# A change to a kernel

A Trainium2 kernel in raw Bass. Each change is traced through the code before it is run; then its result is given, and at the end why.

## The inputs

From the reference program:

~~~python
kernel_name = 'mk_lm_tower_d1_tok_ids1024_r4_bc5884'
~~~

The reference program's inputs, by name, type and shape:

~~~text
x: int32 [128, 128]
L0_tok_weights: float32 [1026, 256]
L0_attn_in_proj_weight: float32 [768, 256]
L0_attn_in_proj_bias: float32 [768]
L0_attn_out_proj_weight: float32 [256, 256]
L0_attn_out_proj_bias: float32 [256]
L0_ffn_router_w: float32 [256, 8]
L0_ffn_w_gate: float32 [8, 256, 128]
L0_ffn_w_up: float32 [8, 256, 128]
L0_ffn_w_down: float32 [8, 128, 256]
L0_ffn_ws_gate: float32 [256, 256]
L0_ffn_ws_up: float32 [256, 256]
L0_ffn_ws_down: float32 [256, 256]
~~~

## The kernel

This version passes the check below. Parts that the changes do not touch are left out, as marked.

~~~python
from contextlib import ExitStack
import concourse.bass as bass
from concourse import mybir
import numpy as np
ALU = mybir.AluOpType
ACT = mybir.ActivationFunctionType
AX = mybir.AxisListType
F32 = mybir.dt.float32
F32R = mybir.dt.float32r
BF16 = mybir.dt.bfloat16
I32 = mybir.dt.int32
U32 = mybir.dt.uint32
P = 128
NB = 128
D = 256
K = D // P
H = 16
HD = D // H
SLOT = 32
QUADS = H // 4
E = 8
# ... lines 22 to 26 left out
NPOS = NB + 1
def even(n):
    return n + n % 2
OFFSET = [sum(even(i + 2) for i in range(b)) for b in range(NB + 1)]
ROWS = OFFSET[NB]
CT = 3
C = CT * P
NC = ROWS // C
assert NC * C == ROWS and NC % 2 == 0
GB = 8
NG = NB // GB
# ... lines 38 to 41 left out
C_ID, C_TRI, C_DIAG, C_IOTA, C_COL, C_OFF, C_HEAD = 0, 128, 192, 448, 576, 704, 832
C_KEEP, C_ALL = 448, 896
W_GU, W_DN, W_O, W_R, W_ALL = 0, 5120, 7680, 8192, 8208
# ... lines 45 to 71 left out
BATCHES = batches()
HOT = 96
EARLY = 9
READY = sum(OFFSET[b0] < C for _, b0, _ in BATCHES)
assert all(g < EARLY for g, b0, _ in BATCHES if OFFSET[b0] < C)
def tower(nc, x, table, consts, rows_of, w_qk, w_v, b_qk, b_v, b_o, w_ffn, out):
    ctx = ExitStack()
    with ctx:
        def sb(name, shape, dt=F32):
            return ctx.enter_context(nc.sbuf_tensor(name, shape, dt))
        def sem(name):
            return ctx.enter_context(nc.semaphore(name))
        biased_dram = nc.dram_tensor("biased_rows", (NPOS, D), F32, kind="Internal").ap()
        rows_dram = nc.dram_tensor("compact_rows", (ROWS, D), F32, kind="Internal").ap()
        psum = ctx.enter_context(nc.psum_tensor("psum", [P, 8, 512], F32))
        bank = [psum[:, i, :] for i in range(8)]
        den = psum[:, 0:4, :].rearrange("p q (h b) -> p (q h) b", b=NB)
# ... lines 89 to 95 left out
        ctxT = sb("ctxT", [P, K, ROWS])
        keep = sb("keep", [P, C_KEEP])
        pos_row = sb("pos_row", [P, NB], U32)
        rows_sb = sb("rows_sb", [P, CT * (NC + 1)], I32)
        table_idx = sb("table_idx", [P, 2, CT], U32)
        out_idx = sb("out_idx", [P, 2, WB], U32)
        vals = sb("vals", [P, NB + D])
        small = sb("small", [P, 192])
# ... lines 104 to 107 left out
        ctx_hi = sb("ctx_hi", [P, K, C], F32R)
        ctx_lo = sb("ctx_lo", [P, K, C], F32R)
        region = sb("region", [P, 10496])
        def part(base, at, *dims):
            n = int(np.prod(dims))
            v = base[:, at:at + n]
            if len(dims) == 1:
                return v
            names = "abcd"[:len(dims)]
            return v.rearrange(f"p ({' '.join(names)}) -> p {' '.join(names)}",
                               **{m: d for m, d in zip(names, dims)})
        ident = keep[:, C_ID:C_ID + P]
        tri = part(keep, C_TRI, E, E)
        diag = keep[0:H, C_DIAG:C_DIAG + D]
        count = vals[:, 0:NB]
        v = vals[:, NB:NB + D]
        ET = part(region, 0, H, P)
        rden = part(region, 2048, 2, H * GB)
        cv = part(region, 2304, 2, GB, D)
        ctxn = part(region, 6400, 2, GB, D)
# ... lines 128 to 130 left out
        t2b = part(region, 3328, 2, D)
        xnT = part(region, 3840, K, NPOS + 1)
        qT = part(region, 4100, QUADS, NPOS + 1)
        kT = part(region, 4620, QUADS, NPOS + 1)
        cst = part(region, 5140, C_ALL - C_KEEP)
        b_v_sb = part(region, 5588, D)
        b_o_sb = part(region, 5844, D)
        b_qk_sb = part(region, 6100, 2 * QUADS)
        Es = part(region, 6400, H, NPOS)
        w_v_sb = part(region, 8464, K, D)
        scan = part(region, 8976, 2, 2, NB // 2 + NB)
        x_sb = region[:, 9744:9744 + NB].bitcast(I32)
        pos = part(region, 9872, NB)
        valid = part(region, 10000, NB)
        Qd = part(region, 10128, QUADS, H)
        iota = cst[:, C_IOTA - C_KEEP:C_IOTA - C_KEEP + P]
        col = cst[:, C_COL - C_KEEP:C_COL - C_KEEP + NB]
        off = cst[:, C_OFF - C_KEEP:C_OFF - C_KEEP + NB]
        head_mask = cst[:, C_HEAD - C_KEEP:C_HEAD - C_KEEP + QUADS * H].rearrange("p (g h) -> p g h", g=QUADS)
        flat = ctxT[:, :, :].rearrange("p k r -> p (k r)")
        stage = flat[:, 0:W_ALL]
        onehot = flat[:, W_ALL:W_ALL + P * NB // 2].bitcast(BF16).rearrange("p (b q) -> p b q", b=NB)
# ... lines 153 to 161 stand in the diff
        mv = small[:, 18:24].rearrange("p (t s) -> p t s", s=2)
        rstd = small[:, 24:27]
        veps = small[:, 27:30]
        minus_half = small[:, 30:33]
        smax = small[:, 57:73]
        nmax = small[:, 73:89]
        qmax = small[0:H, 89:90]
# ... lines 169 to 174 stand in the diff
        lmax, lsum, lrec = small[:, 98:101], small[:, 101:104], small[:, 104:107]
        weight = small[:, 107:107 + 2 * CT * E].rearrange("p (b t e) -> p b t e", b=2, t=CT)
        den_more = small[:, 171:187]
        dcount = small[0:H, 155:171]
        Ed = small[0:H, 33:49]
        ones16 = small[0:H, 94:96]
        special = sb("special", [H, D + P + 2])
        Vb = region[0:H, 10192:10192 + D]
        cVb = special[:, 0:D]
        m129 = special[:, 0:D]
        E129 = special[:, D:D + P + 1]
        Vdiag = flat[0:H, W_ALL + P * NB // 2:W_ALL + P * NB // 2 + D]
        ETk = flat[0:H, W_ALL + P * NB // 2 + D:W_ALL + P * NB // 2 + D + P]
        ET129 = sb("ET129", [P, H])
        ld_table, ld_x, ld_const, ld_w, ld_bias, ld_stage, ld_rows = (
            sem(n) for n in ("ld_table", "ld_x", "ld_const", "ld_w", "ld_bias", "ld_stage", "ld_rows"))
        zeroed = sem("zeroed")
        dve_step = sem("dve_step")
        table_var, table_rstd, table_norm, table_biased = (
            sem(n) for n in ("table_var", "table_rstd", "table_norm", "table_biased"))
        biased_stored = sem("biased_stored")
        xnT_ps, xnT_sb, qk_ps, qk_sb, v_ps, v_sb = (
            sem(n) for n in ("xnT_ps", "xnT_sb", "qk_ps", "qk_sb", "v_ps", "v_sb"))
        qd_ready, score_ps, score_max, score_exp = (
            sem(n) for n in ("qd_ready", "score_ps", "score_max", "score_exp"))
        et_ps, et_sb = sem("et_ps"), sem("et_sb")
        pos_ready, hot_dve, hot_pool = sem("pos_ready"), sem("hot_dve"), sem("hot_pool")
        count_ps, count_sb, den_ps = sem("count_ps"), sem("count_sb"), sem("den_ps")
        special_sb = sem("special_sb")
        more_ps, more_sb = sem("more_ps"), sem("more_sb")
        split_act, split_dve, split_pool = sem("split_act"), sem("split_dve"), sem("split_pool")
# ... lines 206 to 212 stand in the diff
        bn_done, veps_done = sem("bn_done"), sem("veps_done")
        xn_done, xT_ps, xhi_done, xlo_done = sem("xn_done"), sem("xT_ps"), sem("xhi_done"), sem("xlo_done")
        router_ps, lmax_done, tanh_done, weight_done = (
            sem("router_ps"), sem("lmax_done"), sem("tanh_done"), sem("weight_done"))
        r_step, r_order = sem("r_step"), sem("r_order")
        gate_done, up_done, silu_done, hid_done = sem("gate_done"), sem("up_done"), sem("silu_done"), sem("hid_done")
        hhi_done, hlo_done, down_done, acc_done, acc_half = (
            sem("hhi_done"), sem("hlo_done"), sem("down_done"), sem("acc_done"), sem("acc_half"))
        passed = sem("passed")
        filled = sem("filled")
        idx_done, gidx_done = sem("idx_done"), sem("gidx_done")
        emb_in, stored_a, stored_b, gathered, gath_free = (
            [sem(f"{n}{i}") for i in range(2)] for n in ("emb_in", "stored_a", "stored_b", "gathered", "gath_free"))
        stored = (stored_a, stored_a, stored_b)
        def after(eng, s, value):
            if not (isinstance(value, int) and value <= 0):
                eng.wait_ge(s, value)
        def after_alone(eng, s, value):
            after(eng, s, value)
# ... lines 232 to 240 stand in the diff
                count[0] += 1
                ins.then_inc(s, 1)
                eng.wait_ge(s, count[0])
            return one
        block = ctx.enter_context(nc.Block())
# ... lines 246 to 253 left out
        def _(sp):
# ... lines 255 to 263 left out
            sp.dma_start(b_v_sb, b_v.to_broadcast([P, D])).then_inc(ld_bias, 16)
            sp.dma_start(b_o_sb, b_o.to_broadcast([P, D])).then_inc(ld_bias, 16)
            sp.dma_start(rows_sb[:, :], rows_of).then_inc(ld_rows, 16)
            sp.dma_start(stage, w_ffn).then_inc(ld_stage, 16)
            sp.wait_ge(ld_const, 32)
            sp.dma_start(rows_dram.rearrange("(p r) d -> p r d", p=P),
                         keep[:, 0:D].unsqueeze(1).to_broadcast([P, ROWS // P, D])).then_inc(filled, 16)
            sp.wait_ge(table_biased, 2)
            sp.dma_start(biased_dram[0:P, :], t2b[:, 0, :]).then_inc(biased_stored, 16)
            sp.dma_start(biased_dram[P:P + 1, :], t2b[0:1, 1, :]).then_inc(biased_stored, 16)
# ... lines 274 to 276 left out
            def store(c, par):
                for t0, t1 in ((0, 2), (2, CT)):
                    after(sp, acc_done, 15 * c + 12 + t1)
                    sp.dma_start(rows_dram[bass.ds(c * C + t0 * P, (t1 - t0) * P), :].rearrange("(t p) d -> p t d", p=P),
                                 acc[:, par, t0:t1]).then_inc(stored[t0][par], 16)
            def write_out(m, par, b0, n):
                after(sp, gathered[par], nth(m, par, 16 * WB) + 16 * n)
                sp.dma_start(out[:, bass.ds(b0, n), :], gath[:, par, 0:n, :]).then_inc(gath_free[par], 16)
# ... lines 285 to 298 left out
        def _(pe):
            mm = nc.tensor.matmul
# ... lines 301 to 339 left out
            for h in range(H):
                last = nc.tensor.transpose(bank[4 + h // 4][:, (h % 4) * P:(h % 4 + 1) * P], Es[:, h, 0:P], ident)
                if h % 4 == 3:
                    last.then_inc(et_ps, 1)
            nc.tensor.transpose(bank[1][0:H, 0:P], Es[:, :, P], ident).then_inc(et_ps, 1)
            pe.wait_ge(score_exp, 9)
            nc.tensor.transpose(bank[2][:, 0:H], E129[:, 0:P], ident[0:H, 0:H]).then_inc(et_ps, 1)
            pe.wait_ge(pos_ready, 1)
            pe.wait_ge(zeroed, 2)
            for b in range(NB):
                if b % GB == 0:
                    pe.wait_ge(hot_dve if b < HOT else hot_pool, (b % HOT) // GB + 1)
                last = mm(bank[3][:, b:b + 1], onehot[:, b, :], ones_bf, start=True, stop=True)
            last = mm(bank[3][0:H, 256:257], is129.to_broadcast([P, H]), ones_bf, start=True, stop=True)
            last.then_inc(count_ps, 1)
# ... lines 355 to 357 left out
            mm(bank[4][:, 0:H], ETk, dcount, start=True, stop=True).then_inc(more_ps, 1)
            for h in range(H):
                last = mm(den[:, h, :], ET[:, h, :], count, start=True, stop=True)
            last.then_inc(den_ps, 1)
# ... lines 362 to 368 stand in the diff
                    if b1 == NB:
                        pe.wait_ge(last_sb, 1)
                        o = OFFSET[NB] - OFFSET[b0]
                        last = mm(bank[6 + k][:, o - 2:o], m129[:, k * P:(k + 1) * P], ones16, start=True, stop=True)
# ... lines 373 to 402 stand in the diff
            def split3(o, lhs, rhs, start, stop):
                mm(o, lhs[0], rhs[0], start=start, stop=False)
# ... lines 405 to 411 stand in the diff
                elif i == 1:
                    after(pe, r_step, c)
                elif i in (2, 3, 4):
                    after(pe, h2_done, 3 * c + i - 1)
                else:
                    after(pe, xlo_done, 3 * c + i - 4)
            def project(c, par, t):
                after(pe, ctxhi_done, c + 1)
                after(pe, ctxlo_done, c + 1)
                front_free(c, t)
                for k in range(K):
                    lhs = (ctx_hi[:, k, t * P:(t + 1) * P], ctx_lo[:, k, t * P:(t + 1) * P])
                    last = split3(front_bank(c, par, t)[:, 0:D], lhs, (wo_hi[:, k * D:(k + 1) * D], wo_lo[:, k * D:(k + 1) * D]),
                                  k == 0, k == K - 1)
                last.then_inc(proj_done, 1)
            def transpose_x(c, par, t):
                after(pe, xn_done, 3 * c + t + 1)
# ... lines 429 to 435 stand in the diff
                front_free(c, 6)
                o = front_bank(c, par, 6)
                for t in range(CT):
                    cols = slice(t * P, (t + 1) * P)
                    for k in range(K):
                        mm(o[:, t * 16:t * 16 + 16], xT_hi[:, par, k, cols], wr[:, k, :, :].rearrange("p a e -> p (a e)"),
                           start=(k == 0), stop=False)
                    for k in range(K):
                        last = mm(o[:, t * 16:t * 16 + E], xT_lo[:, par, k, cols], wr[:, k, 0, :], start=False, stop=(k == K - 1))
                last.then_inc(router_ps, 1)
            def block_in(c, par, j, which, done, free):
                after(pe, free, 10 * c + j - 1)
                o = bank[2 * (j % 2) + which][:, 0:C]
                for k in range(K):
                    at = ((2 * j + which) * K + k) * P
                    last = split3(o, (wgu_hi[:, at:at + P], wgu_lo[:, at:at + P]), (xT_hi[:, par, k, :], xT_lo[:, par, k, :]),
                                  k == 0, k == K - 1)
# ... lines 453 to 457 left out
            def down(c, par, p, t):
# ... lines 459 to 462 left out
                for e in range(2):
                    j = 2 * p + e
                    slot = (10 * par + j) % 4
                    lhs = (hid_hi[:, slot, t * P:(t + 1) * P], hid_lo[:, slot, t * P:(t + 1) * P])
                    rhs = (wdn_hi[:, j * D:(j + 1) * D], wdn_lo[:, j * D:(j + 1) * D])
                    if p < 4:
                        last = split3(o[:, e * D:(e + 1) * D], lhs, rhs, True, True)
# ... lines 470 to 484 stand in the diff
                for p in range(5):
                    ahead = [[], [lambda: project(nxt, npar, 0), lambda: project(nxt, npar, 1)],
                             [lambda: project(nxt, npar, 2)],
                             [lambda: transpose_x(nxt, npar, 0), lambda: transpose_x(nxt, npar, 1)],
# ... lines 489 to 506 left out
            for t in range(CT):
                down(NC - 1, 1, 4, t)
        @block.scalar
        def _(act):
            A = nc.scalar.activation
            act.wait_ge(xnT_ps, 1)
            A(xnT, bank[0][:, 0:K * (NPOS + 1)].rearrange("p (k n) -> p k n", k=K), ACT.Copy).then_inc(xnT_sb, 1)
            act.wait_ge(ld_bias, 48)
            for i in range(2 * QUADS):
                act.wait_ge(qk_ps, i // 2 + 1)
                dst = (qT if i < QUADS else kT)[:, i % QUADS, :]
                N1 = NPOS + 1
                A(dst, bank[1 + i // 2][:, (i % 2) * N1:(i % 2 + 1) * N1], ACT.Identity,
                  bias=b_qk_sb[:, i:i + 1]).then_inc(qk_sb, 1)
            for i in range(8):
                act.wait_ge(score_max, i + 1)
                for j in range(2):
                    h = 4 * (2 * (i // 4) + j) + i % 4
                    last = A(Es[:, h, :], bank[i][:, j * NPOS:(j + 1) * NPOS], ACT.Exp, bias=nmax[:, h:h + 1], scale=SCALE)
# ... lines 526 to 531 stand in the diff
            act.wait_ge(et_ps, 5)
            A(ETk, bank[1][0:H, 0:P], ACT.Copy).then_inc(et_sb, 1)
            act.wait_ge(et_ps, 6)
            A(ET129[:, :], bank[2][:, 0:H], ACT.Copy).then_inc(et_sb, 1)
            act.wait_ge(ld_stage, 16)
            A(wgu_hi[:, :], stage[:, W_GU:W_DN], ACT.Copy).then_inc(split_act, 1)
            A(wdn_hi[:, :], stage[:, W_DN:W_O], ACT.Copy).then_inc(split_act, 1)
            A(wo_hi[:, :], stage[:, W_O:W_R], ACT.Copy).then_inc(split_act, 1)
            A(wr[:, :, 0, :], stage[:, W_R:W_ALL].rearrange("p (k e) -> p k e", k=K), ACT.Copy).then_inc(split_act, 1)
# ... lines 541 to 543 left out
            def cv_part(g):
                after(act, unit_ps, QUADS * (g - 1))
                for i in range(5):
                    last = A(cv[:, g % 2, i, :], v, ACT.Copy, scale=count[:, GB * g + i:GB * g + i + 1])
                last.then_inc(cv_act, 1)
            act.wait_ge(score_ps, 9)
            act.wait_ge(biased_stored, 32)
            act.wait_ge(special_sb, 1)
            cv_part(0)
            cv_part(1)
# ... lines 554 to 577 stand in the diff
                A(xT_hi[:, par, :, t * P:(t + 1) * P], front_bank(c, par, 3 + t)[:, 0:D].rearrange("p (k n) -> p k n", k=K),
                  ACT.Copy).then_inc(xhi_done, 1)
            def tanh_half(c):
                after(act, lmax_done, c + 1)
                A(logit[:, 3, :], logit[:, 2, :], ACT.Tanh, scale=0.5).then_inc(tanh_done, 1)
            def silu(c, j):
                n = 10 * c + j
                after(act, gate_done, n + 1)
                after(act, hid_done, n - 1)
                A(sg[:, j % 2, :], bank[2 * (j % 2)][:, 0:C], ACT.Silu).then_inc(silu_done, 1)
            def hid_high(c, par, j):
                after(act, hid_done, 10 * c + j + 1)
                after(act, down_done, 15 * c + 3 * ((j - 4) // 2 + 1))
# ... lines 591 to 596 stand in the diff
                for p in range(5):
                    silu(c, 2 * p)
                    hid_high(c, par, 2 * p)
                    if p == 0:
                        tanh_half(c)
# ... lines 602 to 611 left out
        def _(dve):
            V = nc.vector
            link = follow(dve, dve_step, [0])
# ... lines 615 to 622 left out
            V.tensor_scalar(veps[:, 0:2], mv[:, 0:2, 1], EPS, None, ALU.add).then_inc(table_var, 1)
            dve.wait_ge(table_rstd, 1)
            for t in range(2):
                V.tensor_scalar(t2n[:, t, :], t2[:, t, :], mv[:, t, 0:1], rstd[:, t:t + 1],
                                ALU.subtract, ALU.mult).then_inc(table_norm, 1)
            dve.wait_ge(ld_bias, 48)
            for t in range(2):
                V.tensor_tensor(t2b[:, t, :], t2[:, t, :], b_o_sb, ALU.add).then_inc(table_biased, 1)
# ... lines 631 to 635 left out
            src, step = 0, 1
            while step < NB:
                link(V.tensor_tensor(scan[:, 1 - src, :, Z:], scan[:, src, :, Z:], scan[:, src, :, Z - step:Z + NB - step], ALU.max))
                src, step = 1 - src, 2 * step
# ... lines 640 to 644 left out
            V.tensor_scalar(is129, pos[:, NB - 1:NB], float(NPOS), None, ALU.is_equal).then_inc(pos_ready, 1)
            def hots(i):
                cols = slice(GB * i, GB * (i + 1))
                V.tensor_tensor(onehot[:, cols, :], iota.unsqueeze(1).to_broadcast([P, GB, P]),
                                pos[:, cols].unsqueeze(2).to_broadcast([P, GB, P]), ALU.is_equal).then_inc(hot_dve, 1)
# ... lines 650 to 652 left out
            V.tensor_tensor(v, bank[5][:, 0:D], b_v_sb, ALU.add).then_inc(v_sb, 1)
            V.tensor_tensor(Vb, bank[5][0:H, D:2 * D], b_v_sb[0:H, :], ALU.add).then_inc(v_sb, 1)
            dve.wait_ge(qk_sb, 8)
            V.tensor_tensor(Qd, head_mask, qT[:, :, P:P + 1].to_broadcast([P, QUADS, H]), ALU.mult).then_inc(qd_ready, 1)
            for i in range(8):
# ... lines 658 to 660 left out
                V.tensor_scalar(nmax[:, h0:h0 + 5:4], smax[:, h0:h0 + 5:4], -SCALE, None, ALU.mult).then_inc(score_max, 1)
            dve.wait_ge(score_ps, 9)
            link(V.tensor_reduce(qmax, bank[0][0:H, 0:NPOS], axis=AX.X, op=ALU.max))
            V.tensor_scalar(qmax, qmax, -SCALE, None, ALU.mult).then_inc(score_max, 1)
            for i in range(2, HOT // GB):
                hots(i)
            dve.wait_ge(count_ps, 1)
            V.tensor_copy(count, bank[3][:, 0:NB]).then_inc(count_sb, 1)
            V.tensor_copy(c129, bank[3][0:H, 256:257]).then_inc(count_sb, 1)
# ... lines 670 to 672 left out
            V.tensor_scalar(dcount, keep[0:H, C_ID:C_ID + H], c129, None, ALU.mult)
            V.tensor_scalar(Ed, keep[0:H, C_ID:C_ID + H], E129[:, P:P + 1], None, ALU.mult)
            link(V.tensor_scalar(cVb, Vb, c129, None, ALU.mult))
            V.tensor_tensor(Vdiag, cVb, diag, ALU.mult).then_inc(special_sb, 1)
            dve.wait_ge(split_act, 4)
            V.tensor_tensor(wdn_lo[:, :], stage[:, W_DN:W_O], wdn_hi[:, :].bitcast(F32), ALU.subtract).then_inc(split_dve, 1)
            V.tensor_tensor(wo_lo[:, :], stage[:, W_O:W_R], wo_hi[:, :].bitcast(F32), ALU.subtract).then_inc(split_dve, 1)
            V.tensor_tensor(wr[:, :, 1, :], stage[:, W_R:W_ALL].rearrange("p (k e) -> p k e", k=K),
                            wr[:, :, 0, :].bitcast(F32), ALU.subtract).then_inc(split_dve, 1)
# ... lines 682 to 726 stand in the diff
                after_alone(dve, stats_done, 3 * (c + 1))
                for t in range(CT):
                    last = V.bn_aggr(mv[:, t, :], stats[:, t, :])
                last.then_inc(bn_done, 1)
                after(dve, bn_done, c + 1)
                V.tensor_scalar(veps, mv[:, :, 1], EPS, None, ALU.add).then_inc(veps_done, 1)
            def normalise(c, par):
# ... lines 734 to 746 stand in the diff
            def softmax_in(c, par):
                after(dve, router_ps, c + 1)
                ps = front_bank(c, par, 6)[:, 0:CT * 16].rearrange("p (t a e) -> p t a e", a=2, e=E)
                V.tensor_copy(L[0], ps[:, :, 1, :]).then_inc(r_order, 1)
                after(dve, r_order, R * c + 1)
                V.tensor_tensor(L[1], ps[:, :, 0, :], L[0], ALU.add).then_inc(r_step, 1)
                after(dve, r_step, c + 1)
                V.tensor_reduce(lmax, L[1], axis=AX.X, op=ALU.max).then_inc(r_order, 1)
                after(dve, r_order, R * c + 2)
                V.tensor_tensor(L[2], L[1], lmax.unsqueeze(2).to_broadcast([P, CT, E]), ALU.subtract).then_inc(lmax_done, 1)
            def softmax_out(c, par):
                mine = L[1].unsqueeze(3).to_broadcast([P, CT, E, E])
                other = L[1].unsqueeze(2).to_broadcast([P, CT, E, E])
                V.tensor_tensor(G[0], other, mine, ALU.is_equal).then_inc(r_order, 1)
                after(dve, r_order, R * c + 3)
                V.tensor_tensor(G[0], G[0], tri.unsqueeze(1).to_broadcast([P, CT, E, E]), ALU.mult)
                V.tensor_tensor(G[1], other, mine, ALU.is_gt).then_inc(r_order, 1)
                after(dve, r_order, R * c + 4)
                V.tensor_tensor(G[0], G[0], G[1], ALU.add).then_inc(r_order, 1)
                after(dve, r_order, R * c + 5)
                V.tensor_reduce(L[4], G[0], axis=AX.X, op=ALU.add).then_inc(r_order, 1)
                after(dve, tanh_done, c + 1)
                V.tensor_scalar(L[5], L[3], -1.0, 1.0, ALU.mult, ALU.add).then_inc(r_order, 1)
                after(dve, r_order, R * c + 7)
                V.reciprocal(L[5], L[5]).then_inc(r_order, 1)
                after(dve, r_order, R * c + 8)
                V.scalar_tensor_tensor(L[3], L[3], 1.0, L[5], ALU.add, ALU.mult).then_inc(r_order, 1)
                after(dve, r_order, R * c + 9)
                V.tensor_reduce(lsum, L[3], axis=AX.X, op=ALU.add).then_inc(r_order, 1)
                after(dve, r_order, R * c + 10)
                V.reciprocal(lrec, lsum)
                V.scalar_tensor_tensor(L[5], L[4], TOP - 0.5, L[3], ALU.is_lt, ALU.mult).then_inc(r_order, 1)
                after(dve, r_order, R * c + 11)
                V.tensor_tensor(weight[:, par], L[5], lrec.unsqueeze(2).to_broadcast([P, CT, E]), ALU.mult).then_inc(weight_done, 1)
            def hidden(c, j):
# ... lines 782 to 786 left out
                V.tensor_tensor(hid[:, j % 2, :], bank[2 * (j % 2) + 1][:, 0:C], sg[:, j % 2, :], ALU.mult).then_inc(hid_done, 1)
            def add_experts(c, par, p, t):
# ... lines 789 to 791 left out
                a = acc[:, par, t, :]
                after(dve, acc_done, 15 * c + U - 2)
                if p < 4:
                    if p == 0:
                        after(dve, weight_done, c + 1)
                    w = weight[:, par, t, :]
                    V.scalar_tensor_tensor(a, b[:, 0:D], w[:, 2 * p:2 * p + 1], a, ALU.mult, ALU.add).then_inc(acc_half, 1)
                    after(dve, acc_half, 12 * c + U + 1)
# ... lines 800 to 813 stand in the diff
                for p in range(5):
                    def back(t):
                        if p > 0:
                            add_experts(c, par, p - 1, t)
# ... lines 818 to 820 left out
                    if p == 1 and not last:
                        residual(nxt, npar, 0)
                    if p == 2 and not last:
                        residual(nxt, npar, 2)
                        variance(nxt)
                    if p == 3 and not last:
                        x_low(nxt, npar, 0)
                    if p == 4 and not last:
                        x_low(nxt, npar, 2)
# ... lines 830 to 841 left out
                    if p == 2 and not last:
                        normalise(nxt, npar)
            all_chunks(dve, chunk)
            for t in range(CT):
                add_experts(NC - 1, 1, 4, t)
        @block.gpsimd
        def _(pool):
            G = nc.gpsimd
            G.memset(t2[:, 1, :], 0.0).then_inc(zeroed, 1)
            G.memset(minus_half, -0.5)
            G.memset(ones2, 1.0)
            G.memset(ones_bf, 1.0)
            G.memset(scan[:, :, :, 0:NB // 2], 0.0).then_inc(zeroed, 1)
            pool.wait_ge(zeroed, 2)
            pool.wait_ge(table_var, 1)
            G.tensor_tensor(rstd[:, 0:2], veps[:, 0:2], minus_half[:, 0:2], ALU.pow).then_inc(table_rstd, 1)
            pool.wait_ge(pos_ready, 1)
            for i in range((NB - HOT) // GB):
                for b in range(HOT + GB * i, HOT + GB * (i + 1)):
                    last = G.tensor_scalar(onehot[:, b, :], iota, pos[:, b:b + 1], None, ALU.is_equal)
# ... lines 862 to 869 stand in the diff
            pool.wait_ge(special_sb, 1)
            for g in range(NG):
                after(pool, unit_ps, QUADS * (g - 1))
# ... lines 873 to 889 stand in the diff
                        after(pool, gath_free[par], nth(m, par, 16) + 16)
                        G.tensor_copy(out_idx[:, par, 0:n], pos_row[:, bass.ds(b0, n)]).then_inc(gidx_done, 1)
                        after_alone(pool, gidx_done, m + 1)
                    G.indirect_dma_start(out=gath[:, par, i, :], out_offset=None, in_=rows_dram[:, :],
                                         in_offset=bass.IndirectOffsetOnAxis(ap=out_idx[:, par, i:i + 1], axis=0)
                                         ).then_inc(gathered[par], 16)
                return step
            def hid_low(c, par, j):
# ... lines 898 to 916 stand in the diff
                result = gather(c - 1, 1 - par, (c - 1) * WB, n)
                for j in range(FB):
                    hid_low(c, par, j)
                    if not last:
                        if j < CT:
                            rows(j)
                        if j == 0:
                            ctx_low(c + 1)
                        if j == 4:
                            inverse_std(c + 1)
# ... lines 927 to 932 left out
            for par in range(2):
                pool.wait_ge(stored_a[par], 16 * (NC // 2))
                pool.wait_ge(stored_b[par], 16 * (NC // 2))
                pool.wait_ge(emb_in[par], 16 * CT * len(range(par, NC + 1, 2)))
            for i in range(NB - REST):
# ... lines 938 to 974 left out
~~~

## The check

Each version is built for the chip and then run in the instruction-level simulator with its race detector on. The run must end, and the outputs must be finite and agree with the reference within bounds. A version can fail by a data race, a semaphore race, a deadlock, NaN or inf, wrong values, a read of memory that it has not written, or a refusal by the build. The simulator fills memory that was never written with NaN and refuses most reads of bytes that still belong to an earlier tile.

## Change 1, to the kernel above

~~~diff
--- before.py
+++ after.py
@@ -153,9 +153,13 @@
         hid = part(region, 0, 2, C)
         sg = part(region, 2 * C, 2, C)
         xn = part(region, 4 * C, CT, D)
-        emb = part(region, 2304, 2, CT, D)
-        acc = part(region, 3840, 2, CT, D)
+        rows_acc = part(region, 2304, 2, 2, CT, D)
+        emb, acc = rows_acc[:, :, 0], rows_acc[:, :, 1]
         gath = part(region, 6400, 2, WB, D)
+        first_at = ROWS - CT * D
+        assert first_at >= OFFSET[GB * (NG - 1)]
+        emb_first = ctxT[:, 0, first_at:].rearrange("p (t d) -> p t d", d=D)
+        xn_first = ctxT[:, 1, first_at:].rearrange("p (t d) -> p t d", d=D)
         logit = part(region, 5376, 6, CT * E)
         cmp = part(region, 5520, 2, CT * E * E)
         stats = small[:, 0:18].rearrange("p (t s) -> p t s", s=6)
@@ -169,6 +173,7 @@
         e129 = small[0:H, 90:91]
         c129 = small[0:H, 91:92]
         rden129 = small[0:H, 92:93]
+        warm = small[:, 93:94]
         ones2 = small[:, 94:96]
         ones_bf = small[:, 96:97].bitcast(BF16)[:, 0:1]
         is129 = small[:, 97:98].bitcast(BF16)[:, 0:1]
@@ -206,7 +211,7 @@
         cv_act, cv_pool = sem("cv_act"), sem("cv_pool")
         unit_ps, unit_norm, rden_ready = sem("unit_ps"), sem("unit_norm"), sem("rden_ready")
         tr_ps = [sem("tr_ps0"), sem("tr_ps1")]
-        tr_act, tr_dve = sem("tr_act"), sem("tr_dve")
+        tr_out = sem("tr_out")
         last_ps, last_sb = sem("last_ps"), sem("last_sb")
         ctxhi_done, ctxlo_done = sem("ctxhi_done"), sem("ctxlo_done")
         proj_done, h2_done, stats_done, rstd_done = sem("proj_done"), sem("h2_done"), sem("stats_done"), sem("rstd_done")
@@ -232,9 +237,11 @@
             eng.sem_inc(passed, 1)
         def nth(c, par, each):
             return (each // 2) * (c - par)
+        def first_chunk(c):
+            return isinstance(c, int) and c == 0
         def front_bank(c, par, i):
-            if isinstance(c, int) and c == 0:
-                return bank[(1, 2, 3, 1, 2, 3, 4)[i]]
+            if first_chunk(c):
+                return bank[(1, 2, 3, 1, 2, 3, 1)[i]]
             return bank[6 + (par + i) % 2]
         def follow(eng, s, count):
             def one(ins):
@@ -362,7 +369,7 @@
             def transposes(g):
                 def step(n, b0, b1, k):
                     pe.wait_ge(unit_norm, QUADS * (g + 1))
-                    after(pe, (tr_act, tr_dve)[k], n)
+                    after(pe, tr_out, K * n + k - 1)
                     for b in range(b0, b1):
                         o = OFFSET[b] - OFFSET[b0]
                         last = nc.tensor.transpose(bank[6 + k][:, o:o + P], ctxn[:, g % 2, b - GB * g, k * P:(k + 1) * P], ident)
@@ -373,30 +380,6 @@
                     last.then_inc(tr_ps[k], 1)
                 return [lambda n=n, b0=b0, b1=b1, k=k: step(n, b0, b1, k)
                         for n, (gg, b0, b1) in enumerate(BATCHES) if gg == g for k in range(K)]
-            pe.wait_ge(more_sb, 1)
-            for g in range(NG):
-                pe.wait_ge(cv_act, g + 1)
-                pe.wait_ge(cv_pool, g + 1)
-                work = transposes(g - 1) if g else []
-                for q in range(QUADS):
-                    u = QUADS * g + q
-                    after(pe, unit_norm, u - 1)
-                    for i in range(4):
-                        h = 4 * q + i
-                        o = bank[4 + u % 2][:, i * P:(i + 1) * P].rearrange("p (b d) -> p b d", b=GB)
-                        whole = g < NG - 1
-                        last = mm(o, ET[:, h, :], cv[:, g % 2, :, h * HD:(h + 1) * HD], start=True, stop=whole)
-                        if not whole:
-                            last = mm(o[:, GB - 1, :], ETk, Vdiag[:, h * HD:(h + 1) * HD], start=False, stop=True)
-                    last.then_inc(unit_ps, 1)
-                    if work:
-                        work.pop(0)()
-                assert not work
-            pe.wait_ge(rden_ready, NG)
-            mm(bank[0][0:H, 0:D], ET129[:, :], cv[:, (NG - 1) % 2, GB - 1, :], start=True, stop=False)
-            mm(bank[0][0:H, 0:D], Ed, cVb, start=False, stop=True)
-            mm(bank[0][0:H, D:D + 1], ET129[:, :], count[:, NB - 1:NB], start=True, stop=False)
-            mm(bank[0][0:H, D:D + 1], Ed, c129, start=False, stop=True).then_inc(last_ps, 1)
             pe.wait_ge(split_act, 4)
             pe.wait_ge(split_dve, 3)
             pe.wait_ge(split_pool, 1)
@@ -405,7 +388,7 @@
                 mm(o, lhs[0], rhs[1], start=False, stop=False)
                 return mm(o, lhs[1], rhs[0], start=False, stop=stop)
             def front_free(c, i):
-                if isinstance(c, int) and c == 0:
+                if first_chunk(c):
                     return
                 if i == 0:
                     after(pe, xlo_done, 3 * c - 1)
@@ -429,7 +412,7 @@
                 front_free(c, 3 + t)
                 o = front_bank(c, par, 3 + t)
                 for k in range(K):
-                    last = nc.tensor.transpose(o[:, k * P:(k + 1) * P], xn[:, t, k * P:(k + 1) * P], ident)
+                    last = nc.tensor.transpose(o[:, k * P:(k + 1) * P], (xn_first if first_chunk(c) else xn)[:, t, k * P:(k + 1) * P], ident)
                 last.then_inc(xT_ps, 1)
             def route(c, par):
                 after(pe, xlo_done, 3 * (c + 1))
@@ -470,15 +453,38 @@
                     else:
                         last = split3(o[:, 0:D], lhs, rhs, e == 0, e == 1)
                 last.then_inc(down_done, 1)
+            pe.wait_ge(more_sb, 1)
+            for g in range(NG):
+                pe.wait_ge(cv_act, g + 1)
+                pe.wait_ge(cv_pool, g + 1)
+                work = transposes(g - 1) if g else []
+                for q in range(QUADS):
+                    u = QUADS * g + q
+                    after(pe, unit_norm, u - 1)
+                    for i in range(4):
+                        h = 4 * q + i
+                        o = bank[4 + u % 2][:, i * P:(i + 1) * P].rearrange("p (b d) -> p b d", b=GB)
+                        whole = g < NG - 1
+                        last = mm(o, ET[:, h, :], cv[:, g % 2, :, h * HD:(h + 1) * HD], start=True, stop=whole)
+                        if not whole:
+                            last = mm(o[:, GB - 1, :], ETk, Vdiag[:, h * HD:(h + 1) * HD], start=False, stop=True)
+                    last.then_inc(unit_ps, 1)
+                    if g == NG - 1 and q < CT:
+                        pe.wait_ge(rden_ready, NG)
+                        project(0, 0, q)
+                    if work:
+                        work.pop(0)()
+                assert not work
+            mm(bank[0][0:H, 0:D], ET129[:, :], cv[:, (NG - 1) % 2, GB - 1, :], start=True, stop=False)
+            mm(bank[0][0:H, 0:D], Ed, cVb, start=False, stop=True)
+            mm(bank[0][0:H, D:D + 1], ET129[:, :], count[:, NB - 1:NB], start=True, stop=False)
+            mm(bank[0][0:H, D:D + 1], Ed, c129, start=False, stop=True).then_inc(last_ps, 1)
             for t in range(CT):
-                project(0, 0, t)
+                transpose_x(0, 0, t)
             for step in transposes(NG - 1):
                 step()
-            for t in range(CT):
-                transpose_x(0, 0, t)
             route(0, 0)
-            pe.wait_ge(tr_act, len(BATCHES))
-            pe.wait_ge(tr_dve, len(BATCHES))
+            pe.wait_ge(tr_out, K * len(BATCHES))
             def chunk(c, par, first=False, last=False):
                 nxt, npar = c + 1, 1 - par
                 after(pe, xlo_done, 3 * (c + 1))
@@ -526,6 +532,7 @@
                 last.then_inc(score_exp, 1)
             act.wait_ge(score_max, 9)
             A(E129, bank[0][0:H, 0:NPOS], ACT.Exp, bias=qmax, scale=SCALE).then_inc(score_exp, 1)
+            A(warm, ident[:, 0:1], ACT.Silu)
             for i in range(4):
                 act.wait_ge(et_ps, i + 1)
                 A(ET[:, 4 * i:4 * i + 4, :].rearrange("p h q -> p (h q)"), bank[4 + i][:, :], ACT.Copy).then_inc(et_sb, 1)
@@ -554,24 +561,24 @@
             def ctx_high(c):
                 after(act, proj_done, 3 * c)
                 A(ctx_hi[:, :, :], ctxT[:, :, bass.ds(c * C, C)], ACT.Copy).then_inc(ctxhi_done, 1)
-            for g in range(NG):
+            def columns_out(g):
+                for n, (gg, b0, b1) in enumerate(BATCHES):
+                    if gg == g:
+                        for k in range(K):
+                            act.wait_ge(tr_ps[k], n + 1)
+                            if n == 0 and k == 0:
+                                act.wait_ge(split_dve, 3)
+                                act.wait_ge(split_pool, 1)
+                                act.wait_ge(split_act, 4)
+                                act.wait_ge(count_ps, 1)
+                            A(ctxT[:, k, OFFSET[b0]:OFFSET[b1]], bank[6 + k][:, 0:OFFSET[b1] - OFFSET[b0]], ACT.Copy).then_inc(tr_out, 1)
+            for g in range(NG - 1):
                 if g + 2 < NG:
                     cv_part(g + 2)
-                for n, (gg, b0, b1) in enumerate(BATCHES):
-                    if gg == g:
-                        act.wait_ge(tr_ps[0], n + 1)
-                        if n == 0:
-                            act.wait_ge(split_dve, 3)
-                            act.wait_ge(split_pool, 1)
-                            act.wait_ge(split_act, 4)
-                            act.wait_ge(count_ps, 1)
-                        A(ctxT[:, 0, OFFSET[b0]:OFFSET[b1]], bank[6][:, 0:OFFSET[b1] - OFFSET[b0]], ACT.Copy).then_inc(tr_act, 1)
+                columns_out(g)
                 if g == EARLY:
-                    act.wait_ge(tr_dve, READY)
-                    act.wait_ge(tr_act, READY)
+                    act.wait_ge(tr_out, K * READY)
                     ctx_high(0)
-            act.wait_ge(tr_act, len(BATCHES))
-            act.wait_ge(tr_dve, len(BATCHES))
             def x_high(c, par, t):
                 after(act, xT_ps, 3 * c + t + 1)
                 after(act, up_done, 10 * (c - 1))
@@ -591,6 +598,8 @@
                 A(hid_hi[:, (10 * par + j) % 4, :], hid[:, j % 2, :], ACT.Copy).then_inc(hhi_done, 1)
             for t in range(CT):
                 x_high(0, 0, t)
+            columns_out(NG - 1)
+            act.wait_ge(tr_out, K * len(BATCHES))
             def chunk(c, par, first=False, last=False):
                 if not last:
                     ctx_high(c + 1)
@@ -682,45 +691,11 @@
             dve.wait_ge(more_ps, 1)
             V.tensor_copy(den_more, bank[4][:, 0:H]).then_inc(more_sb, 1)
             dve.wait_ge(more_sb, 1)
-            def columns_out(g, i):
-                mine = [(n, b0, b1) for n, (gg, b0, b1) in enumerate(BATCHES) if gg == g]
-                if i < len(mine):
-                    n, b0, b1 = mine[i]
-                    dve.wait_ge(tr_ps[1], n + 1)
-                    if n == 0:
-                        dve.wait_ge(split_dve, 3)
-                        dve.wait_ge(split_pool, 1)
-                        dve.wait_ge(count_ps, 1)
-                    V.tensor_copy(ctxT[:, 1, OFFSET[b0]:OFFSET[b1]], bank[7][:, 0:OFFSET[b1] - OFFSET[b0]]).then_inc(tr_dve, 1)
-            dve.wait_ge(den_ps, 1)
-            for g in range(NG):
-                if g == NG - 1:
-                    link(V.tensor_tensor(den[:, :, NB - 1], den[:, :, NB - 1], den_more, ALU.add))
-                V.reciprocal(rden[:, g % 2, :].rearrange("p (h b) -> p h b", b=GB),
-                             den[:, :, GB * g:GB * (g + 1)]).then_inc(rden_ready, 1)
-                dve.wait_ge(rden_ready, g + 1)
-                for q in range(QUADS):
-                    u = QUADS * g + q
-                    dve.wait_ge(unit_ps, u + 1)
-                    if q == 0 and g >= 2:
-                        for k in range(K):
-                            dve.wait_ge(tr_ps[k], sum(gg <= g - 2 for gg, _, _ in BATCHES))
-                    V.tensor_tensor(
-                        ctxn[:, g % 2, :, q * 4 * HD:(q + 1) * 4 * HD].rearrange("p b (h d) -> p h b d", h=4),
-                        bank[4 + u % 2].rearrange("p (h b d) -> p h b d", h=4, b=GB),
-                        rden[:, g % 2, q * 4 * GB:(q + 1) * 4 * GB].rearrange("p (h b) -> p h b", h=4).unsqueeze(3)
-                        .to_broadcast([P, 4, GB, HD]), ALU.mult).then_inc(unit_norm, 1)
-                    if q == 2:
-                        columns_out(g - 1, 0)
-                columns_out(g - 1, 1)
-            dve.wait_ge(last_ps, 1)
-            link(V.reciprocal(rden129, bank[0][0:H, D:D + 1]))
-            V.scalar_tensor_tensor(m129, bank[0][0:H, 0:D], rden129, diag, ALU.mult, ALU.mult).then_inc(last_sb, 1)
             def residual(c, par, t):
                 after(dve, proj_done, 3 * c + t + 1)
                 after(dve, emb_in[par], nth(c, par, 16 * CT) + 16 * CT)
                 after(dve, stored[t][par], nth(c, par, 16))
-                V.tensor_tensor(acc[:, par, t, :], front_bank(c, par, t)[:, 0:D], emb[:, par, t, :], ALU.add).then_inc(h2_done, 1)
+                V.tensor_tensor(acc[:, par, t, :], front_bank(c, par, t)[:, 0:D], (emb_first if first_chunk(c) else emb[:, par])[:, t, :], ALU.add).then_inc(h2_done, 1)
                 after(dve, h2_done, 3 * c + t + 1)
                 V.bn_stats(stats[:, t, :], acc[:, par, t, :]).then_inc(stats_done, 1)
             def variance(c):
@@ -734,13 +709,44 @@
                 after(dve, rstd_done, c + 1)
                 after(dve, xT_ps, 3 * c)
                 for t in range(CT):
-                    V.tensor_scalar(xn[:, t, :], acc[:, par, t, :], mv[:, t, 0:1], rstd[:, t:t + 1],
+                    V.tensor_scalar((xn_first if first_chunk(c) else xn)[:, t, :], acc[:, par, t, :], mv[:, t, 0:1], rstd[:, t:t + 1],
                                     ALU.subtract, ALU.mult).then_inc(xn_done, 1)
             def x_low(c, par, t):
                 after(dve, xhi_done, 3 * c + t + 1)
                 cols = slice(t * P, (t + 1) * P)
                 V.tensor_tensor(xT_lo[:, par, :, cols], front_bank(c, par, 3 + t)[:, 0:D].rearrange("p (k n) -> p k n", k=K),
                                 xT_hi[:, par, :, cols].bitcast(F32), ALU.subtract).then_inc(xlo_done, 1)
+            def sums_inverse(g):
+                if g == NG - 1:
+                    link(V.tensor_tensor(den[:, :, NB - 1], den[:, :, NB - 1], den_more, ALU.add))
+                V.reciprocal(rden[:, g % 2, :].rearrange("p (h b) -> p h b", b=GB),
+                             den[:, :, GB * g:GB * (g + 1)]).then_inc(rden_ready, 1)
+            dve.wait_ge(den_ps, 1)
+            sums_inverse(0)
+            for g in range(NG):
+                dve.wait_ge(rden_ready, g + 1)
+                for q in range(QUADS):
+                    u = QUADS * g + q
+                    dve.wait_ge(unit_ps, u + 1)
+                    if q == 0 and g >= 2:
+                        for k in range(K):
+                            dve.wait_ge(tr_ps[k], sum(gg <= g - 2 for gg, _, _ in BATCHES))
+                    V.tensor_tensor(
+                        ctxn[:, g % 2, :, q * 4 * HD:(q + 1) * 4 * HD].rearrange("p b (h d) -> p h b d", h=4),
+                        bank[4 + u % 2].rearrange("p (h b d) -> p h b d", h=4, b=GB),
+                        rden[:, g % 2, q * 4 * GB:(q + 1) * 4 * GB].rearrange("p (h b) -> p h b", h=4).unsqueeze(3)
+                        .to_broadcast([P, 4, GB, HD]), ALU.mult).then_inc(unit_norm, 1)
+                    if q == 1 and g < NG - 1:
+                        sums_inverse(g + 1)
+                    if g == NG - 1 and q < CT:
+                        residual(0, 0, q)
+            variance(0)
+            dve.wait_ge(last_ps, 1)
+            link(V.reciprocal(rden129, bank[0][0:H, D:D + 1]))
+            V.scalar_tensor_tensor(m129, bank[0][0:H, 0:D], rden129, diag, ALU.mult, ALU.mult).then_inc(last_sb, 1)
+            normalise(0, 0)
+            for t in range(CT):
+                x_low(0, 0, t)
             L = [logit[:, i, :].rearrange("p (t e) -> p t e", e=E) for i in range(6)]
             G = [cmp[:, i, :].rearrange("p (t i j) -> p t i j", i=E, j=E) for i in range(2)]
             R = 11
@@ -800,14 +806,6 @@
                     V.scalar_tensor_tensor(a, b[:, D:2 * D], w[:, 2 * p + 1:2 * p + 2], a, ALU.mult, ALU.add).then_inc(acc_done, 1)
                 else:
                     V.tensor_tensor(a, b[:, 0:D], a, ALU.add).then_inc(acc_done, 1)
-            for t in range(CT):
-                residual(0, 0, t)
-            variance(0)
-            columns_out(NG - 1, 0)
-            columns_out(NG - 1, 1)
-            normalise(0, 0)
-            for t in range(CT):
-                x_low(0, 0, t)
             softmax_in(0, 0)
             def chunk(c, par, first=False, last=False):
                 nxt, npar = c + 1, 1 - par
@@ -862,8 +860,23 @@
                 last.then_inc(hot_pool, 1)
             pool.wait_ge(split_act, 1)
             G.tensor_tensor(wgu_lo[:, :], stage[:, W_GU:W_DN], wgu_hi[:, :].bitcast(F32), ALU.subtract).then_inc(split_pool, 1)
+            def fetch_rows(c, par):
+                def step(t):
+                    if t == 0:
+                        after(pool, h2_done, 3 * (c - 1))
+                        G.tensor_copy(table_idx[:, par, :], rows_sb[:, bass.ds(CT * c, CT)].bitcast(U32)).then_inc(idx_done, 1)
+                        after_alone(pool, idx_done, c + 1)
+                    G.indirect_dma_start(out=(emb_first if first_chunk(c) else emb[:, par])[:, t, :], out_offset=None, in_=biased_dram[:, :],
+                                         in_offset=bass.IndirectOffsetOnAxis(ap=table_idx[:, par, t:t + 1], axis=0)
+                                         ).then_inc(emb_in[par], 16)
+                return step
+            def inverse_std(c):
+                after(pool, veps_done, c + 1)
+                G.tensor_tensor(rstd, veps, minus_half, ALU.pow).then_inc(rstd_done, 1)
+            def ctx_low(c):
+                after(pool, ctxhi_done, c + 1)
+                G.tensor_tensor(ctx_lo[:, :, :], ctxT[:, :, bass.ds(c * C, C)], ctx_hi[:, :, :].bitcast(F32), ALU.subtract).then_inc(ctxlo_done, 1)
             pool.wait_ge(biased_stored, 32)
-            pool.wait_ge(ld_rows, 16)
             pool.wait_ge(count_sb, 2)
             pool.wait_ge(v_sb, 1)
             pool.wait_ge(score_ps, 9)
@@ -873,17 +886,18 @@
                 for i in range(5, GB):
                     last = G.tensor_scalar(cv[:, g % 2, i, :], v, count[:, GB * g + i:GB * g + i + 1], None, ALU.mult)
                 last.then_inc(cv_pool, 1)
-            after(pool, unit_ps, QUADS * (NG - 1))
-            def fetch_rows(c, par):
-                def step(t):
-                    if t == 0:
-                        after(pool, h2_done, 3 * (c - 1))
-                        G.tensor_copy(table_idx[:, par, :], rows_sb[:, bass.ds(CT * c, CT)].bitcast(U32)).then_inc(idx_done, 1)
-                        after_alone(pool, idx_done, c + 1)
-                    G.indirect_dma_start(out=emb[:, par, t, :], out_offset=None, in_=biased_dram[:, :],
-                                         in_offset=bass.IndirectOffsetOnAxis(ap=table_idx[:, par, t:t + 1], axis=0)
-                                         ).then_inc(emb_in[par], 16)
-                return step
+                if g == 2:
+                    pool.wait_ge(ld_rows, 16)
+                    pool.wait_ge(split_act, 4)
+                    pool.wait_ge(split_dve, 3)
+                    for t in range(CT):
+                        fetch_rows(0, 0)(t)
+            ctx_low(0)
+            inverse_std(0)
+            pool.wait_ge(last_ps, 1)
+            for t in range(CT):
+                fetch_rows(1, 1)(t)
+            pool.wait_ge(tr_out, K * len(BATCHES))
             def gather(m, par, b0, n):
                 def step(i):
                     if i == 0:
@@ -898,19 +912,6 @@
                 after(pool, hhi_done, 10 * c + j + 1)
                 slot = (10 * par + j) % 4
                 G.tensor_tensor(hid_lo[:, slot, :], hid[:, j % 2, :], hid_hi[:, slot, :].bitcast(F32), ALU.subtract).then_inc(hlo_done, 1)
-            def inverse_std(c):
-                after(pool, veps_done, c + 1)
-                G.tensor_tensor(rstd, veps, minus_half, ALU.pow).then_inc(rstd_done, 1)
-            def ctx_low(c):
-                after(pool, ctxhi_done, c + 1)
-                G.tensor_tensor(ctx_lo[:, :, :], ctxT[:, :, bass.ds(c * C, C)], ctx_hi[:, :, :].bitcast(F32), ALU.subtract).then_inc(ctxlo_done, 1)
-            for c in range(2):
-                for t in range(CT):
-                    fetch_rows(c, c)(t)
-            ctx_low(0)
-            inverse_std(0)
-            pool.wait_ge(tr_act, len(BATCHES))
-            pool.wait_ge(tr_dve, len(BATCHES))
             def chunk(c, par, first=False, last=False):
                 rows = fetch_rows(c + 2, par)
                 n = 0 if first else REST - (c - 1) * WB if last else WB
~~~

### Trace

**Step 1. The hunks.**
- Layout: `emb` and `acc` interleave in `rows_acc` at region 2304; new `emb_first` and `xn_first` in the tail of `ctxT`.
- `warm` takes small column 93.
- `tr_act`/`tr_dve` become `tr_out`.
- `first_chunk` is added; the chunk-0 router bank goes from 4 to 1.
- PE: `transposes` wait `K * n + k - 1`; split waits move ahead of the group loop; `project(0, 0, q)` moves into the last group; `transpose_x` precedes the last transposes.
- ACT: Silu warm-up; ACT copies both k halves; the last group's copies follow `x_high`.
- DVE: `columns_out` is gone; reciprocals run one group ahead; residuals sit in the last group; `normalise` and `x_low` move up.
- Pool: chunk-0 fetch at g == 2, chunk-1 fetch after `last_ps`; helpers move up.

**Step 2. Layout.** ROWS = 2 + 2·(4+6+…+128) + 130 = 8448, so NC = 22, `first_at` = 7680, and OFFSET[120] = 7440. The assert holds. `rows_acc` spans 2304..5376: emb0 2304..3072, acc0 3072..3840, emb1 3840..4608, acc1 4608..5376. It ends where `logit` begins. `cv` slot 0 is 2304..4352, slot 1 is 4352..6400. The rearranges use four names at most, and "abcd" supplies four.

**Step 3. May `emb_first` be filled at g == 2?** It is flat 7680..8448, over `wo` and `wr` staging and 240 words of `onehot`. The fetch waits `split_act` 4 and `split_dve` 3, the readers of that staging; the earlier `count_sb` 2 follows `count_ps`, after all onehot matmuls. `biased_stored` 32 orders its source and `ld_rows` 16 its indices. Groups 0 to 14 copy only columns below 7440, so nothing overwrites it before the residual.

**Step 4. `xn_first`.** Flat 16128..16896 covers the end of `onehot`, plus `Vdiag` and `ETk` on partitions 0..15. DVE waits `last_ps` before `normalise`, and PE issues that increment after every last-group `ETk`/`Vdiag` matmul; matmuls complete in program order, as the Trainium skill's TensorE page states. ACT's last-group copies overwrite both new buffers only after three `x_high` calls, hence after `xT_ps` 3; `xn_done` carries the residual reads too. The overlay closes there.

**Step 5. acc0 over `cv` slot 0.** Residual q in group 15 follows `dve.wait_ge(unit_ps, u + 1)` with u = 60..62, so group 14's slot-0 reads are over. Group 15 reads slot 1. The emb1 fetch crosses both slots but waits `last_ps` 1, which includes the extra cv slot-1 matmul.

**Step 6. `tr_out`.** ACT alone increments it, in order (0,0), (0,1), (1,0)… Copy (n-1, k) leaves 2(n-1)+k+1 = 2n+k-1, exactly the PE wait. At n=0 the values are -1 and 0, skipped; n=1, k=0 gives 1. After group 9 ACT itself waits 2·READY, already issued. The final 2·len(BATCHES) is reached after `columns_out(NG - 1)`. No other engine contributes.

**Step 7. Reciprocals ahead.** At group g, q=1, rden slot (g+1)%2 is overwritten. Its previous readers are units through 4g-1. PE unit 4g+1 waited `unit_norm` 4g, and DVE waited `unit_ps` 4g+2, so those reads are complete. The count of `rden_ready` reaches 16 at g=14, q=1; PE waits 16 before `project` writes banks 1, 2, 3, which belonged to `den`. That also precedes bank 0's reuse.

**Step 8. Can the new order deadlock?** In group 15 PE unit 60 precedes project 0; DVE unit 60 precedes residual 0; unit 61 needs only `unit_norm` 60. Project needs `ctxlo_done`, which Pool reaches after its sixteenth cv portion. Then `last_ps` → `normalise` (with Pool's `inverse_std`) → PE `transpose_x` → ACT `x_high` → last transposes and copies; `last_sb` is incremented before `normalise`. The chain has no backward edge.

**Step 9. Warm-up operand.** `ident` in `keep` is what PE transposes use; ACT trails them through `et`/score semaphores, though the PE's constant-load wait is in left-out lines. Column 93 lies between `rden129` (92) and `ones2` (94). Nothing reads `warm`.

**Step 10. Router bank, new value 1.** `front_bank(0, 0, 6)` is now bank[1]. `route(0, 0)` first waits `xlo_done` 3, so the transposed rows in banks 1, 2, 3 have been read. Its write is safe.

Who reads it? `softmax_in(0, 0)` waits `router_ps` 1, then DVE reads bank 1 columns 0:48 twice: the copy to `L[0]`, and, after an `r_order` wait, the add to `L[1]` that increments `r_step`.

What writes bank 1 next? PE goes on to `pe.wait_ge(tr_out, K * len(BATCHES))`, then chunk 0, whose first line is `after(pe, xlo_done, 3 * (c + 1))`. In `block_in`, j=0, which=1 the output is `bank[2 * (j % 2) + which][:, 0:C]` = bank 1, columns 0:384. Its guard is `after(pe, free, 10 * c + j - 1)`, with value -1 at c=0, j=0, and `after` skips it.

**Step 11. Does another wait order those two?** `xlo_done` 3 is incremented by DVE before `softmax_in`. `tr_out` comes from ACT and says nothing about DVE's router reads. `r_step` is waited in `front_free` case i == 1, but that returns at once for c=0; later cases concern chunk 1. The gate block of j=0 goes to bank 0, also with guard -1, so its duration is only delay. With bank 4 the first rewriter was `down`, which consumes hidden values DVE makes after the softmax reads, so no `r_step` wait was needed. The call sites inside the PE chunk are left out; no printed line orders the pair.

**Step 12. Consequence.** PE can write bank 1 while DVE reads it. The Trainium skill's PSUM page calls TensorE writes against VectorE reads in one bank and quadrant a collision, not arbitrated; here even the columns overlap.

**Step 13. Weighing.** The overlays, `tr_out` counts and reordered loops close. The only open pair is DVE's router reads of bank 1 against the up projection of chunk 0, j=0. No cycle stops the run earlier, and the lack of order holds on every schedule, so a race report is forecast. The residual doubt is a wait in the left-out PE chunk lines.

Verdict before the run: it fails with a data race (chance of passing: 12 in 100).

### Result

The version failed with a data race.

~~~text
PsumBankConflict: PSUM bank conflict (core 0): DVE READ(psum) and the earlier PE WRITE(psum) both use PSUM bank 1, partitions 0-31, and nothing orders them: the earlier instruction is PE instruction #790 and engine DVE is only synchronized with PE instructions through #778.
Prior Instruction I-1203 :  PE Matmult out=[dt.float32@psum_set+512:[[4096, 128], [1, 384]]] in=[dt.float32r@xT_hi_set+384:[[1536, 128], [1, 384]], dt.float32r@wgu_lo_set+384:[[5120, 128], [1, 128]]] start_tensor_calc=False stop_tensor_calc=True tile_size=(128, 128) tile_position=(0, 0)  update:S[up_done]++1
Current Instruction I-3600 : DVE TensorCopy wait:S[router_ps]>=1 out=[dt.float32@region_set+5376:[[10496, 128], [1, 24]]] in=[dt.float32@psum_set+520:[[4096, 128], [16, 3], [1, 8]]]  update:S[r_order]++1
~~~

## Trying a fix

Steps 10 and 11 found it: PE #790, the `up_done` matmul over columns 0:384 of bank 1, against the DVE copy after `router_ps`, DVE having seen PE only through #778. The final `1` in `front_bank` sets it off; the router needs a bank outside the first blocks.

~~~diff
--- before.py
+++ after.py
@@ -242,5 +242,5 @@
         def front_bank(c, par, i):
             if first_chunk(c):
-                return bank[(1, 2, 3, 1, 2, 3, 1)[i]]
+                return bank[(1, 2, 3, 1, 2, 3, 4)[i]]
             return bank[6 + (par + i) % 2]
         def follow(eng, s, count):
~~~

Bank 4 last held unit 62. DVE normalises it before `x_low`, and `route` waits `xlo_done` 3, so the router write is ordered. Block projections use banks 0 to 3; the next writer of bank 4 is likely `down`, which needs hidden values DVE makes after its router reads. No semaphore count or space total changes. The remaining risk is a second fault in the moved overlays or left-out lines, which the early report could have hidden. Chance of passing: 92 in 100.

The patched version passed the check.

The pass confirms that the pair in bank 1 was the only fault the check met. The patch cures it by moving the router output, adds no wait, and gives up only the move to bank 1; the other printed hunks of the change stay. The forecast's next writer of bank 4 rests on left-out lines and was marked likely. The patched version was not run on a chip.

## Why change 1 failed

The rule is the PSUM page's, enforced by the check: two engines on one bank and quadrant need ordering. Before the change the router output stood in bank 4, outside banks 0 to 3 of `block_in`, so a guard that waits for nothing did no harm there. That page says the hardware does not arbitrate, so a chip run could raise `PSUM_COLLISION` or read overwritten logits.

The trace in hindsight. Steps 10 and 11 decided it. Step 13's residual doubt, a wait in the left-out PE chunk lines, is settled by the message. False in part is step 9: "ACT trails them through `et`/score semaphores"; the warm-up precedes ACT's `et_ps` waits, so only `score_max` and earlier waits stand before it. Step 11's account of bank 4, "the first rewriter was `down`", rests on left-out lines, since the output bank of `down` is not printed. Step 10's "columns 0:48 twice" is loose: the copy reads only columns 8:16, 24:32 and 40:48, and the add reads 0:8, 16:24 and 32:40, so each column is read once; the overlap with the matmul stands. The overlays and the `tr_out` counts agree with the code, and the patched version keeps them.

To carry over. When a tile is moved to another PSUM bank, see that its write comes after the bank's earlier users on other engines, then find the next writer of the new bank and evaluate its guard at the first trip: a guard value of zero or less is no wait, so some other line must order that writer after the readers of the moved tile.
